# A change to a kernel

A Trainium2 kernel in Tile. Each change is traced through the code before it is run; then its result is given, and at the end why.

## The inputs

From the reference program:

~~~python
kernel_name = 'mk_conv_seq_d2_conv_nchw1024_0b55bf'
~~~

The reference program's inputs, by name, type and shape:

~~~text
x: float32 [4, 1024, 56, 56]
L0_conv_w1: float32 [256, 1024, 1, 1]
L0_conv_b1: float32 [256]
L0_conv_w_off: float32 [18, 256, 3, 3]
L0_conv_b_off: float32 [18]
L0_conv_w2: float32 [256, 256, 3, 3]
L0_conv_b2: float32 [256]
L0_conv_w3: float32 [1024, 256, 1, 1]
L0_conv_b3: float32 [1024]
L1_conv_w1: float32 [256, 1024, 1, 1]
L1_conv_b1: float32 [256]
L1_conv_g1: float32 [256]
L1_conv_be1: float32 [256]
L1_conv_w2: float32 [256, 256, 3, 3]
L1_conv_b2: float32 [256]
L1_conv_g2: float32 [256]
L1_conv_be2: float32 [256]
L1_conv_w3: float32 [1024, 256, 1, 1]
L1_conv_b3: float32 [1024]
L1_conv_g3: float32 [1024]
L1_conv_be3: float32 [1024]
L1_conv_residual_scale: float32 [1]
~~~

## The kernel

This version passes the check below. Parts that the changes do not touch are left out, as marked.

~~~python
from contextlib import ExitStack
import concourse.bass as bass
import concourse.tile as tile
from concourse import mybir
from concourse.masks import make_identity
from concourse._compat import with_exitstack
F32 = mybir.dt.float32
I32 = mybir.dt.int32
AF = mybir.ActivationFunctionType
ALU = mybir.AluOpType
N, CIN, H, W = 4, 1024, 56, 56
CB = 256
KC = CIN // 128
KB = CB // 128
HW = H * W
ROWS = 8
BLK = ROWS * W
NJ = H // ROWS
NB = N * NJ
PW = W + 2
TAPS = 9
OFFS = 2 * TAPS
QUADS = H // 4 // 2
HALF = 4 * QUADS
PIECE = QUADS * W
SEQ = (1, 2, 3, 4, 0, 5)
TARGET = (0, 0, 1, 2, 3, 3)
WIN = (2, 4, 5)
EARLY = (2, 4)
SIZES = (512, 512, 512, 512, 384, 384, 320)
STARTS = [sum(SIZES[:j]) for j in range(NJ)]
NTILES = (HW + 127) // 128
NT = 4
QB = ROWS * PW
QFULL = QB // 128
QREST = QB - QFULL * 128
TPAD = 1
TROWS = PW * (PW - 1) + TPAD
EPS = 1e-5
COLS = {}
_at = 0
for _n, _k in (("a_b1", KB), ("a_b2", KB), ("a_b3", KC),
               ("b1", KB), ("g1", KB), ("be1", KB),
               ("b2", KB), ("g2", KB), ("be2", KB),
               ("b3", KC), ("g3", KC), ("be3", KC)):
    COLS[_n] = _at
    _at += _k
NCOLS = _at
# ... lines 49 to 64 left out
):
    nc = tc.nc
    const = ctx.enter_context(tc.tile_pool(name="const", bufs=1))
    dram = ctx.enter_context(tc.tile_pool(name="dram", bufs=1, space=bass.MemoryType.DRAM))
    x_v = x.rearrange("n (k p) h w -> n p k (h w)", p=128)
    out_v = out.rearrange("n (k p) h w -> n p k (h w)", p=128)
    x1_d = dram.tile([N, CIN, HW], F32, tag="x1_d", name="x1_d")
    x1_v = x1_d.rearrange("n (k p) q -> n p k q", p=128)
    y1_d = dram.tile([N, CB, HW], F32, tag="y1_d", name="y1_d")
    y1_v = y1_d.rearrange("n (k p) q -> n p k q", p=128)
    tables = [
        dram.tile([TROWS, 2, CB], F32, tag=f"table{n}", name=f"table{n}") for n in range(N)
    ]
    ident = const.tile([128, 128], F32, tag="ident", name="ident")
    make_identity(nc, ident)
    ch = const.tile([128, NCOLS], F32, tag="ch", name="ch")
    nc.sync.dma_start(ch, chan)
    def col(name, k):
        c = COLS[name] + k
        return ch[:, c : c + 1]
    def cols(name, k):
        c = COLS[name]
        return ch[:, c : c + k]
    eps_t = const.tile([128, 1], F32, tag="eps", name="eps_t")
    nc.vector.memset(eps_t, EPS)
    y1_stats = const.tile([128, KB, NB * 6], F32, tag="y1_stats", name="y1_stats")
    y2_stats = const.tile([128, KB, 3 + 2 * 4 * 6], F32, tag="y2_stats", name="y2_stats")
    def scale_shift(stats, k, g, be, name):
        mv = const.tile([128, k, 2], F32, tag=f"mv_{name}", name=f"mv_{name}")
        for i in range(k):
            nc.vector.bn_aggr(mv[:, i, :], stats[:, i])
        return scale_shift_of(mv[:, :, 0], mv[:, :, 1], k, g, be, name)
    def scale_shift_of(mean, var, k, g, be, name, bias=None):
        sc = const.tile([128, k], F32, tag=f"sc_{name}", name=f"sc_{name}")
        sh = const.tile([128, k], F32, tag=f"sh_{name}", name=f"sh_{name}")
        nc.scalar.activation(sc, var, AF.Sqrt, bias=eps_t)
# ... lines 101 to 111 left out
    s_t = const.tile([128, 1], F32, tag="s_t", name="s_t")
    nc.sync.dma_start(s_t, res_scale.to_broadcast([128, 1]))
    e_t = const.tile([128, 1], F32, tag="e_t", name="e_t")
    u_t = const.tile([128, 1], F32, tag="u_t", name="u_t")
    d_t = const.tile([128, 1], F32, tag="d_t", name="d_t")
    m_t = const.tile([128, 1], F32, tag="m_t", name="m_t")
    sp = const.tile([128, 1], F32, tag="sp", name="sp")
# ... lines 119 to 136 left out
    with ExitStack() as l0:
        wp = l0.enter_context(tc.tile_pool(name="w_l0", bufs=1))
        l0a = ExitStack()
        wa = l0a.enter_context(tc.tile_pool(name="w_l0a", bufs=1, side="right"))
        xin = l0a.enter_context(tc.tile_pool(name="xin", bufs=4, side="right"))
        worka = l0a.enter_context(tc.tile_pool(name="work_a", bufs=2, side="right"))
        xres = l0.enter_context(tc.tile_pool(name="xres", bufs=2))
        gat = l0.enter_context(tc.tile_pool(name="gat", bufs=8))
        work = l0.enter_context(tc.tile_pool(name="work", bufs=2))
        w3p = l0.enter_context(tc.tile_pool(name="work3", bufs=3))
        per_image = l0.enter_context(tc.tile_pool(name="per_image", bufs=2))
        ps1 = l0.enter_context(tc.tile_pool(name="ps1", bufs=4, space=bass.MemoryType.PSUM))
        ps2 = l0.enter_context(tc.tile_pool(name="ps2", bufs=1, space=bass.MemoryType.PSUM))
        w1 = wa.tile([128, KC, CB], F32, tag="w1", name="w1")
        w1_v = a_w1.rearrange("(k p) o -> p k o", p=128)
        woff_in = wa.tile([128, KB, 3, 96], F32, tag="woff_in", name="woff_in")
        woff = wa.tile([128, KB, 3, 64], F32, tag="woff", name="woff")
        nc.vector.memset(woff, 0.0)
        boff = wp.tile([128, 2 * TAPS], F32, tag="boff", name="boff")
        w2 = wp.tile([128, KB, TAPS, CB], F32, tag="w2", name="w2")
        w3 = wp.tile([128, KB, CIN], F32, tag="w3", name="w3")
        c1w = wp.tile([128, KC, CB], F32, tag="c1w", name="c1w")
        def load_later():
            nc.sync.dma_start(w2, a_w2.rearrange("(h p) t o -> p h t o", p=128))
            nc.sync.dma_start(w3, a_w3.rearrange("(h p) o -> p h o", p=128))
            nc.sync.dma_start(c1w, b_w1.rearrange("(k p) o -> p k o", p=128))
        sel = wp.tile([KB * 3 * OFFS, OFFS], F32, tag="sel", name="sel")
        pos = wp.tile([128, NTILES, TAPS, 2], F32, tag="pos", name="pos")
        pix_i = wp.tile([128, NTILES], I32, tag="pix_i", name="pix_i")
        nc.gpsimd.iota(pix_i, pattern=[[128, NTILES]], base=0, channel_multiplier=1)
        pix = wp.tile([128, NTILES], F32, tag="pix", name="pix")
        nc.vector.tensor_copy(pix, pix_i)
        row = wp.tile([128, NTILES, 2], F32, tag="row", name="row")
        late = wp.tile([128, NTILES], F32, tag="late", name="late")
        nc.vector.tensor_scalar(late, pix, 0.5, 1.0 / W, op0=ALU.add, op1=ALU.mult)
        nc.vector.tensor_copy(pix_i, late)
        nc.vector.tensor_copy(row[:, :, 0], pix_i)
        nc.vector.tensor_tensor(late, row[:, :, 0], late, ALU.is_gt)
        nc.vector.tensor_sub(row[:, :, 0], row[:, :, 0], late)
        nc.vector.scalar_tensor_tensor(
            row[:, :, 1], row[:, :, 0], -float(W), pix, ALU.mult, ALU.add
        )
        for k in range(TAPS):
            for d, step in ((0, k // 3 - 1), (1, k % 3 - 1)):
                nc.vector.tensor_scalar(
                    pos[:, :, k, d], row[:, :, d], float(step), None, op0=ALU.add
                )
        zero = wp.tile([PW + 2, CB], F32, tag="zero", name="zero")
        nc.vector.memset(zero, 0.0)
        def load_zeros():
            for n in range(N):
                for corner, s in enumerate((0, PW)):
                    first_row = PW - s + TPAD
                    for r0, r1 in ((0, first_row), (first_row + H * PW, TROWS)):
                        if r1 > r0:
                            nc.sync.dma_start(tables[n][r0:r1, corner, :], zero[: r1 - r0, :])
        feats = []
        for i in range(2):
            f = wa.tile([128, KB, ROWS, PW], F32, tag=f"feat{i}", name=f"feat{i}")
            nc.vector.memset(f, 0.0)
            feats.append(f)
        offc = wp.tile([KB * 3 * OFFS, NTILES * 128], F32, tag="offc", name="offc")
        nc.vector.memset(offc, 0.0)
        wts, idxs = {}, {}
        xts = {}
        def load_x(n, j):
            for kk in range(0, KC, 2):
                if (n, j) == (0, 0):
                    nc.sync.dma_start(w1[:, kk : kk + 2], w1_v[:, kk : kk + 2])
                xt = xin.tile([128, 2, BLK], F32, tag="xt", name=f"xt_{n}_{j}_{kk}")
                nc.sync.dma_start(xt, x_v[n, :, kk : kk + 2, j * BLK : (j + 1) * BLK])
                xts[n, j, kk] = xt
        def stage_a(n, j):
            b = n * NJ + j
            acc = ps2.tile([128, KB, 512], F32, tag="wide", name=f"acc1_{b}")
            for k in range(KC):
                xt = xts.pop((n, j, k)) if k % 2 == 0 else xt
                for h in range(KB):
                    nc.tensor.matmul(
                        acc[:, h, :BLK],
                        w1[:, k, h * 128 : (h + 1) * 128],
                        xt[:, k % 2, :],
                        start=(k == 0),
                        stop=(k == KC - 1),
                    )
                yield
            if j > 1:
                stage_b(n, j - 2)
            f = feats[b % 2]
            for h in range(KB):
                nc.scalar.activation(
                    f[:, h, :, 1 : 1 + W],
                    acc[:, h, :BLK].rearrange("p (r w) -> p r w", w=W),
                    AF.Relu,
                    bias=col("a_b1", h),
                )
            yield
            pm = ps1.tile([128, BLK], F32, tag="bank", name=f"pm_{b}")
            for kj in range(3):
                for h in range(KB):
                    nc.tensor.matmul(
                        pm[64 * h : 64 * h + 64, :],
                        woff[:, h, kj, :],
# ... lines 240 to 243 left out
            yield
            part = worka.tile([128, BLK], F32, tag="part", name=f"part_{b}")
            nc.vector.tensor_copy(part, pm)
            for ki in range(3):
                y0, y1 = ROWS * j + 1 - ki, ROWS * (j + 1) + 1 - ki
                lo, hi = max(y0, 0), min(y1, H)
                for h in range(KB):
                    to = (3 * h + ki) * OFFS
                    at = 64 * h + ki * OFFS
                    nc.sync.dma_start(
                        offc[to : to + OFFS, lo * W : hi * W],
                        part[at : at + OFFS, (lo - y0) * W : (hi - y0) * W],
                    )
            ft = worka.tile([128, QFULL + 1, CB], F32, tag="ft", name=f"ft_{b}")
            for half in range(2):
                tp = ps1.tile([128, 2, CB], F32, tag="bank", name=f"ftp_{b}_{half}")
                for i in range(2):
                    t = 2 * half + i
                    m = 128 if t < QFULL else QREST
                    for h in range(KB):
                        fv = f[:, h].rearrange("p r w -> p (r w)")
                        nc.tensor.transpose(
                            tp[:m, i, h * 128 : (h + 1) * 128],
                            fv[:, t * 128 : t * 128 + m],
                            ident,
                        )
                yield
                if half == 0:
                    nc.scalar.copy(ft[:, 0:2, :], tp)
                else:
                    nc.scalar.copy(ft[:, 2, :], tp[:, 0, :])
                    nc.scalar.copy(ft[:QREST, 3, :], tp[:QREST, 1, :])
            q = PW * (ROWS * j + 1)
            for corner, s in enumerate((0, PW)):
                r = q - s + TPAD
                nc.scalar.dma_start(
# ... lines 280 to 282 left out
                nc.scalar.dma_start(
                    tables[n][r + QFULL * 128 : r + QB, corner, :], ft[:QREST, QFULL, :]
                )
        def stage_b(n, j):
            if j == 0:
                wts[n] = per_image.tile([128, 4, NTILES, TAPS], F32, tag="wts", name=f"wts_{n}")
                idxs[n] = per_image.tile([128, NTILES, TAPS], I32, tag="idxs", name=f"idxs_{n}")
            t0 = STARTS[j] // 128
            nt = (SIZES[j] + 127) // 128
            ts = slice(t0, t0 + nt)
            po = ps1.tile([128, NT, TAPS, 2], F32, tag="bank", name=f"po_{n}_{j}")[:, :nt]
            for t in range(nt):
                nc.tensor.matmul(
                    po[:, t].rearrange("p k d -> p (k d)"),
                    offc[:, (t0 + t) * 128 : (t0 + t + 1) * 128],
                    sel,
                    start=True,
                    stop=True,
                )
            shape = [128, NT, TAPS, 2]
            o = work.tile(shape, F32, tag="o", name=f"o_{n}_{j}")[:, :nt]
            oi = work.tile(shape, I32, tag="oi", name=f"oi_{n}_{j}")[:, :nt]
            fl = work.tile(shape, F32, tag="fl", name=f"fl_{n}_{j}")[:, :nt]
            hi = work.tile(shape, F32, tag="hi", name=f"hi_{n}_{j}")[:, :nt]
            lo = work.tile(shape, F32, tag="lo", name=f"lo_{n}_{j}")[:, :nt]
            bb = boff.rearrange("p (o c) -> p o c", o=1).to_broadcast([128, nt, 2 * TAPS])
            nc.vector.tensor_tensor(
                o.rearrange("p t k d -> p t (k d)"),
                po.rearrange("p t k d -> p t (k d)"),
                bb,
                ALU.add,
            )
            nc.vector.tensor_add(o, o, pos[:, ts])
            nc.vector.tensor_scalar(o, o, -1.0, float(H), op0=ALU.max, op1=ALU.min)
            nc.vector.tensor_copy(oi, o)
            nc.vector.tensor_scalar(fl, oi, float(H - 1), None, op0=ALU.min)
            nc.vector.tensor_tensor(hi, fl, o, ALU.is_gt)
            nc.vector.tensor_sub(fl, fl, hi)
            nc.vector.tensor_sub(hi, o, fl)
            nc.vector.tensor_scalar(lo, hi, -1.0, 1.0, op0=ALU.mult, op1=ALU.add)
            for corner in range(4):
                wy, wx = (hi if corner % 2 else lo), (hi if corner // 2 else lo)
                nc.vector.tensor_mul(wts[n][:, corner, ts], wy[:, :, :, 0], wx[:, :, :, 1])
            nc.vector.scalar_tensor_tensor(
                o[:, :, :, 0], fl[:, :, :, 0], float(PW), fl[:, :, :, 1], ALU.mult, ALU.add
            )
            nc.vector.tensor_scalar(
                idxs[n][:, ts], o[:, :, :, 0], float(PW + 1 + TPAD), None, op0=ALU.add
            )
        taps = [(n, j, k) for n in range(N) for j in range(NJ) for k in range(TAPS)]
        samples, turned, accs, r2s = {}, {}, {}, {}
        def sample(n, j, k):
            size = SIZES[j]
            for t in range((size + 127) // 128):
                m = min(128, size - t * 128)
                tile_at = STARTS[j] // 128 + t
                g = gat.tile([128, 4 * CB], F32, tag="g", name=f"g_{n}_{j}_{k}_{t}")
                nc.gpsimd.indirect_dma_start(
                    out=g[:m],
                    out_offset=None,
                    in_=tables[n].rearrange("r q c -> r (q c)"),
                    in_offset=bass.IndirectOffsetOnAxis(
                        ap=idxs[n][:m, tile_at, k : k + 1], axis=0
                    ),
                )
                s = w3p.tile([128, CB], F32, tag="s", name=f"s_{n}_{j}_{k}_{t}", bufs=12)
                wt = wts[n][:m, :, tile_at, k : k + 1]
                nc.scalar.activation(s[:m], g[:m, 0:CB], AF.Copy, scale=wt[:, 0])
                for corner in range(1, 4):
                    nc.vector.scalar_tensor_tensor(
                        s[:m],
                        g[:m, corner * CB : (corner + 1) * CB],
                        wt[:, corner],
                        s[:m],
                        ALU.mult,
                        ALU.add,
                    )
                samples[n, j, k, t] = s
        def turn(n, j, k):
            size = SIZES[j]
            sts = w3p.tile([128, KB, 512], F32, tag="sts", name=f"sts_{n}_{j}_{k}", bufs=2)
            banks = [
                ps1.tile([128, 512], F32, tag="bank", name=f"stp_{n}_{j}_{k}_{h}")
                for h in range(KB)
            ]
            for t in range((size + 127) // 128):
                m = min(128, size - t * 128)
                s = samples.pop((n, j, k, t))
                for h in range(KB):
                    nc.tensor.transpose(
                        banks[h][:, t * 128 : t * 128 + m],
                        s[:m, h * 128 : (h + 1) * 128],
                        ident[:m, :m],
                    )
            for h in range(KB):
                nc.scalar.copy(sts[:, h, :size], banks[h][:, :size])
            turned[n, j, k] = sts
        def tap(n, j, k):
            size = SIZES[j]
            if k == 0:
                accs[n, j] = ps2.tile([128, KB, 512], F32, tag="tap", name=f"acc2_{n}_{j}")
            acc, sts = accs[n, j], turned.pop((n, j, k))
            for o in range(KB):
                for h in range(KB):
                    nc.tensor.matmul(
                        acc[:, o, :size],
                        w2[:, h, k, o * 128 : (o + 1) * 128],
                        sts[:, h, :size],
                        start=(k == 0 and h == 0),
                        stop=(k == TAPS - 1 and h == KB - 1),
                    )
            if k == TAPS - 1:
                r2 = work.tile([128, KB, 512], F32, tag="r2", name=f"r2_{n}_{j}")
                for o in range(KB):
                    nc.scalar.activation(
                        r2[:, o, :size], acc[:, o, :size], AF.Relu, bias=col("a_b2", o)
                    )
                r2s[n, j] = r2
        def stage_c(n, j):
            b = n * NJ + j
            size = SIZES[j]
            blk = slice(STARTS[j], STARTS[j] + size)
            r2 = r2s.pop((n, j))
            acc3 = ps2.tile([128, KB, 512], F32, tag="wide", name=f"acc3_{b}")
            def first(k, x1t):
                for h in range(KB):
                    nc.tensor.matmul(
                        acc3[:, h, :size],
                        c1w[:, k, h * 128 : (h + 1) * 128],
                        x1t,
                        start=(k == 0),
                        stop=(k == KC - 1),
                    )
            def load(kk):
                xr = xres.tile([128, 2, 512], F32, tag="xr", name=f"xr_{b}_{kk}")[
                    :, :, :size
                ]
                nc.sync.dma_start(xr, x_v[n, :, kk : kk + 2, blk])
                return xr
            late = []
            xrs = [load(0)]
            for kk in range(0, KC, 2):
                if kk + 2 < KC:
                    xrs.append(load(kk + 2))
                xr = xrs[kk // 2]
                x1t = w3p.tile([128, 2, 512], F32, tag="x1t", name=f"x1t_{b}_{kk}")[:, :, :size]
                for d in range(2):
                    k = kk + d
                    pr = ps1.tile([128, 512], F32, tag="bank", name=f"pr_{b}_{k}")[:, :size]
                    for h in range(KB):
                        nc.tensor.matmul(
                            pr,
                            w3[:, h, k * 128 : (k + 1) * 128],
                            r2[:, h, :size],
                            start=(h == 0),
                            stop=(h == KB - 1),
                        )
                    nc.vector.scalar_tensor_tensor(
                        x1t[:, d, :], pr, col("a_b3", k), xr[:, d, :], ALU.add, ALU.add
                    )
                    nc.scalar.activation(x1t[:, d, :], x1t[:, d, :], AF.Relu)
                    late.append((k, x1t[:, d, :]))
                    yield
                    if len(late) > 1:
                        first(*late.pop(0))
                        yield
                nc.scalar.dma_start(x1_v[n, :, kk : kk + 2, blk], x1t)
            for args in late:
                first(*args)
            y1 = work.tile([128, KB, 512], F32, tag="y1", name=f"y1_{b}")[:, :, :size]
            for h in range(KB):
                nc.scalar.activation(
                    y1[:, h, :], acc3[:, h, :size], AF.Identity, bias=col("b1", h)
                )
                nc.vector.bn_stats(y1_stats[:, h, b * 6 : b * 6 + 6], y1[:, h, :])
            nc.scalar.dma_start(y1_v[n, :, :, blk], y1)
            yield
        def features(n, j):
            yield from stage_a(n, j)
        def last_positions(n):
            for j in (NJ - 2, NJ - 1):
                stage_b(n, j)
                yield
        def filters():
            pool = l1.enter_context(tc.tile_pool(name="filters", bufs=1, side="right"))
            for p in range(6):
                u.append(pool.tile([128, KB, 3, CB], F32, tag=f"u{p}", name=f"u{p}"))
            rows = b_w2.rearrange("(h p) (i j) o -> i p h j o", p=128, j=3)
            for i, t in ((0, u[0]), (2, u[5]), (1, u[3])):
                nc.sync.dma_start(t, rows[i])
            first_rows.append(
                pool.tile([128, KB, HALF + 2, W], F32, tag="rows", name="rows")
            )
            raw_rows(first_rows[0][:, :, : HALF + 1], 0, 0)
            yield
            w_0, u1, u2, u3, u4, w_2 = (t.rearrange("p h j o -> p (h j o)") for t in u)
            stt = nc.vector.scalar_tensor_tensor
            nc.vector.tensor_add(u1, w_0, w_2)
            yield
            nc.vector.tensor_sub(u2, u3, u1)
            yield
            nc.vector.tensor_add(u1, u3, u1)
            yield
            nc.vector.tensor_scalar_mul(u2, u2, 1.0 / 6)
            nc.vector.tensor_scalar_mul(u1, u1, -1.0 / 6)
            yield
            stt(u4, w_2, 4.0, w_0, ALU.mult, ALU.add)
            yield
            stt(u3, u3, 2.0, u4, ALU.mult, ALU.add)
            yield
            stt(u4, u4, 2.0, u3, ALU.mult, ALU.subtract)
            yield
            nc.vector.tensor_scalar_mul(u3, u3, 1.0 / 24)
            nc.vector.tensor_scalar_mul(u4, u4, 1.0 / 24)
            yield
            nc.vector.tensor_scalar_mul(w_0, w_0, 0.25)
            yield
            for p in EARLY:
                us[p] = pool.tile([128, KB, CB], F32, tag=f"us{p}", name=f"us{p}")
                yield from column_filters(p)
        def column_filters(p):
            w_0, w_1, w_2 = (u[p][:, :, j] for j in range(3))
            nc.vector.tensor_add(us[p], w_0, w_2)
            yield
            nc.vector.tensor_add(w_1, w_1, us[p])
            nc.vector.tensor_scalar_mul(w_1, w_1, 0.5)
            yield
            nc.vector.tensor_sub(us[p], us[p], w_1)
            yield
        def raw_rows(to, n, half):
            lo = HALF * half
            for h in range(KB):
                nc.sync.dma_start(
                    to[:, h].rearrange("p r w -> p (r w)"),
                    y1_v[n, :, h, lo * W : (lo + HALF + 1 - half) * W],
                )
        load_x(0, 0)
        nc.sync.dma_start(woff_in, a_woff.rearrange("(h p) j m -> p h j m", p=128))
        for h in range(KB):
            nc.vector.tensor_copy(
                woff[:, h, :, : 3 * OFFS].rearrange("p j (i c) -> p j i c", c=OFFS),
                woff_in[:, h].rearrange("p j (i c) -> p j i c", c=32)[:, :, :, :OFFS],
            )
        for i in range(KB * 3):
            nc.sync.dma_start(sel[i * OFFS : (i + 1) * OFFS, :], ident[:OFFS, :OFFS])
        nc.sync.dma_start(boff, a_boff.to_broadcast([128, 2 * TAPS]))
        for j in range(NJ):
            if j + 1 < NJ:
                load_x(0, j + 1)
            elif N > 1:
                load_x(1, 0)
            for _ in features(0, j):
                pass
            if j == 1:
                load_later()
            if j == 3:
                load_zeros()
        ahead = iter(taps)
        sample(*next(ahead))
        sample(*next(ahead))
        turn(*taps[0])
        pieces, done, of = [], 0, 1
        for i, (n, j, k) in enumerate(taps):
            if k == 0:
                pieces = [last_positions(n)] if j == 0 else []
                if n + 1 < N:
                    pieces.append(features(n + 1, j))
                if n or j:
                    pieces.append(stage_c(*((n, j - 1) if j else (n - 1, NJ - 1))))
                left = (12 if n + 1 < N else 0) + (17 if n or j else 0) + (2 if j == 0 else 0)
                if (n, j) == (N - 1, 1):
                    l0a.close()
                    pieces.append(filters())
                    left += 10 + 3 * len(EARLY)
            nxt = next(ahead, None)
            if nxt is not None:
                sample(*nxt)
            if i + 1 < len(taps):
                turn(*taps[i + 1])
            tap(n, j, k)
            if k == 4 and n + 1 < N:
                m, l = (n + 1, j + 1) if j + 1 < NJ else (n + 2, 0)
                if m < N:
                    load_x(m, l)
            take = -(-left // (TAPS - k))
            left -= take
            while pieces and (take > 0 or k == TAPS - 1):
                if next(pieces[0], pieces) is pieces:
                    pieces.pop(0)
                else:
                    take -= 1
        for _ in stage_c(N - 1, NJ - 1):
            pass
    sc1, sh1 = scale_shift(y1_stats, KB, cols("g1", KB), cols("be1", KB), "bn1")
    y2p = ctx.enter_context(tc.tile_pool(name="y2", bufs=1))
    y2 = [y2p.tile([128, KB, HW], F32, tag=f"y2_{n}", name=f"y2_{n}") for n in range(N)]
    with l1:
        psq = l1.enter_context(tc.tile_pool(name="psq", bufs=4, space=bass.MemoryType.PSUM))
        psb = l1.enter_context(tc.tile_pool(name="psb", bufs=4, space=bass.MemoryType.PSUM))
        wino = l1.enter_context(tc.tile_pool(name="wino", bufs=1))
        stt = nc.vector.scalar_tensor_tensor
        v, vs = [], []
        for p in range(6):
            t = wino.tile([128, QUADS, KB, PW], F32, tag=f"v{p}", name=f"v{p}")
            for side in (0, PW - 1):
                nc.gpsimd.memset(t[:, :, :, side : side + 1], 0.0)
            v.append(t)
            width = W if p in WIN else PW // 2
            vs.append(wino.tile([128, QUADS, KB, width], F32, tag=f"vs{p}", name=f"vs{p}"))
        for p in range(6):
            if p not in us:
                us[p] = wino.tile([128, KB, CB], F32, tag=f"us{p}", name=f"us{p}")
        sum_t = wino.tile([128, KB, QUADS, W], F32, tag="sum_t", name="sum_t")
        far_t = wino.tile([128, KB, QUADS, W], F32, tag="far_t", name="far_t")
        parts = [(n, half) for n in range(N) for half in range(2)]
        def by_rows(flat):
            return flat.rearrange("p (r h w) -> p r h w", h=KB, w=W)
        rows_t = first_rows[0]
        size = (HALF + 2) * KB * W
        first_d = by_rows(y2[N - 2].rearrange("p h q -> p (h q)")[:, :size])
        next_d = by_rows(rows_t.rearrange("p h r w -> p (h r w)"))
        edge = wino.tile([128, KB, W], F32, tag="edge", name="edge")
        def load(i):
            n, half = parts[i]
            d = next_d if i else first_d
            pieces = []
            if i == 0:
                for h in range(KB):
                    pieces.append((d[:, 1:, h, :], rows_t[:, h, : HALF + 1, :], h))
            else:
                lo = HALF * half
                land = y2[N - 1].rearrange("p h (r w) -> p h r w", w=W)[
                    :, :, lo : lo + HALF + 1 - half
                ]
                if half:
                    nc.sync.dma_start(edge, y1_v[n, :, :, (lo - 1) * W : lo * W])
                raw_rows(land, n, half)
                for h in range(KB):
                    if half:
                        pieces.append((d[:, 0, h, :], edge[:, h], h))
                    pieces.append((d[:, 1 : 1 + HALF + 1 - half, h, :], land[:, h], h))
            nc.gpsimd.memset(d[:, HALF + 1 if half else 0], 0.0)
            for to, of, h in pieces:
                for e in range(2):
                    c = slice(e * (W // 2), (e + 1) * (W // 2))
                    nc.scalar.activation(
                        to[..., c],
                        of[..., 1 - e : W : 2],
                        AF.Relu,
                        bias=sh1[:, h : h + 1],
                        scale=sc1[:, h : h + 1],
                    )
            return d
        def inputs(i, d, ps):
# ... lines 637 to 640 left out
            for hs in [slice(h, h + 1) for h in range(KB)] if i == 0 else [slice(0, KB)]:
                def row(r):
                    return d[:, r : r + 4 * (QUADS - 1) + 1 : 4, hs, :]
                def of(p):
                    return v[p][:, :, hs, 1 : 1 + W]
                if len(ps) == 2:
# ... lines 647 to 676 left out
        def rows_of(n, half, r):
            t = y2[n].rearrange("p o (r w) -> p o r w", w=W)
            r0 = HALF * half + r
            return t[:, :, r0 : r0 + 4 * (QUADS - 1) + 1 : 4, :]
        def halves(i, p):
            n, half = parts[i]
            to = rows_of(n, half, TARGET[p])
            return to[:, :, :, 0:W:2], to[:, :, :, 1:W:2]
        def bank(pool, tag, i, p, width):
            t = pool.tile([128, 512], F32, tag=tag, name=f"{tag}{p}_{i}")
            return t[:, : KB * QUADS * width].rearrange("p (o r c) -> p o r c", o=KB, c=width)
        def products(ps, terms, first=False, last=False, alone=False):
            for o in range(KB):
                of = slice(o * 128, (o + 1) * 128)
# ... lines 691 to 723 left out
        def middle(i, p, q):
            if p in WIN:
                even, _ = halves(i, p)
                products(q, [(u[p][:, :, 1], vs[p][..., :half_w])])
                nc.scalar.copy(even, q)
# ... lines 729 to 746 left out
            def stats(k):
                if i in ENDS:
                    for o in range(KB):
                        at = 3 + (ENDS.index(i) * 4 + k) * 6
                        nc.vector.bn_stats(y2_stats[:, o, at : at + 6], r[k][:, o])
# ... lines 752 to 771 left out
        ENDS = (0, len(parts) - 1)
        between = len(parts) - 2
        CUTS = 2
        moved = wino.tile([128, 2, KB, between * CUTS], F32, tag="moved", name="moved")
        mv_0 = wino.tile([128, KB, 2], F32, tag="mv_0", name="mv_0")
        away = wino.tile([128, KB], F32, tag="away", name="away")
        passed = wino.tile([128, HALF * W // CUTS], F32, tag="passed", name="passed")
        in_sum = wino.tile([128, 2, KB], F32, tag="in_sum", name="in_sum")
        def reference():
            for o in range(KB):
                nc.vector.bn_aggr(mv_0[:, o, :], y2_stats[:, o, 3 : 3 + 4 * 6])
            nc.vector.tensor_scalar_mul(away, mv_0[:, :, 0], -1.0)
# ... lines 784 to 799 left out
        def gather():
            count = float(between * HALF * W)
            whole = y2_stats[:, :, 0:3]
            nc.vector.tensor_reduce(in_sum, moved, mybir.AxisListType.X, ALU.add)
            nc.vector.memset(whole[:, :, 0], count)
            stt(whole[:, :, 1], in_sum[:, 0], 1.0 / count, mv_0[:, :, 0], ALU.mult, ALU.add)
            nc.vector.tensor_mul(in_sum[:, 0], in_sum[:, 0], in_sum[:, 0])
            stt(
                whole[:, :, 2], in_sum[:, 0], -1.0 / count, in_sum[:, 1], ALU.mult, ALU.add
            )
# ... lines 810 to 818 left out
        before, passing = None, iter(())
# ... lines 820 to 841 left out
    ps2 = ctx.enter_context(tc.tile_pool(name="ps2_l1", bufs=1, space=bass.MemoryType.PSUM))
    ps1 = ctx.enter_context(tc.tile_pool(name="ps1_l1", bufs=6, space=bass.MemoryType.PSUM))
    fin = ctx.enter_context(tc.tile_pool(name="fin", bufs=10))
    c3w = fin.tile([128, KB, CIN], F32, tag="c3w", name="c3w", bufs=1)
    nc.sync.dma_start(c3w, b_w3.rearrange("(h p) o -> p h o", p=128))
    def wide(n, j, k, name):
        pz = ps1.tile([128, BLK], F32, tag="bank", name=f"{name}_{n}_{j}_{k}")
        for h in range(KB):
            nc.tensor.matmul(
                pz,
                c3w[:, h, k * 128 : (k + 1) * 128],
                y2[n][:, h, j * BLK : (j + 1) * BLK],
                start=(h == 0),
                stop=(h == KB - 1),
            )
        return pz
    stat = ctx.enter_context(tc.tile_pool(name="stat", bufs=1))
    gram = stat.tile([128, KB, KB, 128], F32, tag="gram", name="gram")
    both = stat.tile([128, KB, 2], F32, tag="both", name="both")
    ref, dev = both[:, :, 0], both[:, :, 1]
    ref_all = stat.tile([128, CB], F32, tag="ref_all", name="ref_all")
    ones = stat.tile([128, 1], F32, tag="ones", name="ones")
    nc.vector.memset(ones, 1.0)
    prod = stat.tile([128, KB, CIN], F32, tag="prod", name="prod")
    mom = stat.tile([128, 3, KC], F32, tag="mom", name="mom")
    chunks = [(n, at, min(128, HW - at)) for n in range(N) for at in range(0, HW, 128)]
    with ExitStack() as l2:
        pixp = l2.enter_context(tc.tile_pool(name="pixels", bufs=3))
        acc_g = ps2.tile([128, KB, 512], F32, tag="acc", name="acc_g")
        def pixels(i):
            tp = ps1.tile([128, 2, CB], F32, tag="bank", name=f"tp_{i}")
            for c, (n, at, m) in enumerate(chunks[i : i + 2]):
                for h in range(KB):
                    nc.tensor.transpose(
                        tp[:m, c, h * 128 : (h + 1) * 128], y2[n][:, h, at : at + m], ident
                    )
            yt = pixp.tile([128, 2, CB + 1], F32, tag="ytp", name=f"ytp_{i}")
            return tp, yt
        def centred(i, tp, yt):
            nc.gpsimd.memset(yt[:, :, CB : CB + 1], 1.0)
            ms = [m for _, _, m in chunks[i : i + 2]]
            for c in range(2) if min(ms) < 128 else (slice(0, 2),):
                m = ms[c] if isinstance(c, int) else 128
                of = ref_all if isinstance(c, int) else (
                    ref_all.rearrange("p (o c) -> p o c", o=1).to_broadcast([128, 2, CB])
                )
                nc.vector.tensor_tensor(yt[:m, c, :CB], tp[:m, c, :], of[:m], ALU.subtract)
        def moments(i, yt):
            for c, (n, at, m) in enumerate(chunks[i : i + 2]):
                for h in range(KB):
                    nc.tensor.matmul(
                        acc_g[:, h, : CB + 1 - h * 128],
                        yt[:m, c, h * 128 : (h + 1) * 128],
                        yt[:m, c, h * 128 :],
                        start=(i == 0 and c == 0),
                        stop=(i + c == len(chunks) - 1),
                    )
        def relu(n, at, to):
            for h in range(KB):
                ys = y2[n][:, h, at:to]
                nc.scalar.activation(
                    ys, ys, AF.Relu, bias=sh2[:, h : h + 1], scale=sc2[:, h : h + 1]
                )
# ... lines 905 to 907 left out
        first = ps1.tile([128, 512], F32, tag="bank", name="first")
# ... lines 909 to 917 left out
        done = 1
        before = None
# ... lines 920 to 939 left out
        def ahead(count):
            for _ in range(count):
                j, k = divmod(len(raw), KC)
                t = stat.tile([128, BLK], F32, tag=f"raw{j}_{k}", name=f"raw_{j}_{k}")
                nc.scalar.copy(t, wide(0, j, k, "pa"))
                raw[0, j, k] = t
        ahead(1)
        mirror = ps1.tile([128, 512], F32, tag="bank", name="mirror")
# ... lines 948 to 950 left out
        pm3 = ps1.tile([128, KC, 3], F32, tag="bank", name="pm3")
        def sums(k, at, of, by):
            for h in range(KB):
                nc.tensor.matmul(
                    pm3[:, k, at],
                    of[:, h, k * 128 : (k + 1) * 128],
                    ones if by is None else by[:, h],
                    start=(h == 0),
                    stop=(h == KB - 1),
                )
        for half in range(2):
            for h in range(KB):
                pg = ps1.tile([128, 512], F32, tag="bank", name=f"pg_{h}_{half}")
# ... lines 964 to 985 left out
    for n in range(N):
        for j in range(NJ):
            blk = slice(j * BLK, (j + 1) * BLK)
            for kk in range(0, KC, 2):
                x1t = fin.tile([128, 2, BLK], F32, tag="x1f", name=f"x1f_{n}_{j}_{kk}")
# ... lines 991 to 1009 left out
def kernel(**inputs):
# ... lines 1011 to 1015 left out
    def per_channel(v):
        return v.reshape(-1, 128).T
    A, B = "L0_conv_", "L1_conv_"
# ... lines 1019 to 1042 left out
    for name, v in laid.items():
        v = _np.ascontiguousarray(v)
        arrays[f"in_{name}_dram"] = v
        args.append(
            nc.dram_tensor(
# ... lines 1048 to 1050 left out
    args.append(nc.dram_tensor("out_0_dram", (N, CIN, H, W), F32, kind="ExternalOutput").ap())
# ... lines 1052 to 1056 left out
~~~

## The check

Each version is built for the chip and then run in the instruction-level simulator with its race detector on. The run must end, and the outputs must be finite and agree with the reference within bounds. A version can fail by a data race, a semaphore race, a deadlock, NaN or inf, wrong values, a read of memory that it has not written, or a refusal by the build. The simulator fills memory that was never written with NaN and refuses most reads of bytes that still belong to an earlier tile. Tile gives a tile its slot at its first write; tiles of one tag take their slots in the order in which the code first writes them, while other ready work may be reordered; a deadlock over slots is found when the kernel is built. The race detector takes semaphore waits and drains, with what follows from them, as order. Queue order serves between TensorE's matmuls and transposes, except in the row-tile case below; on another engine it does not order a compute instruction's write after an earlier compute instruction's read, whatever the distance. It also counts as data races, when nothing orders them, two engines on one PSUM bank and 32-partition quadrant, reads included; two matmuls from different row tiles of one tiling mode into one bank and quadrant; and two Pool instructions in which different Q7 cores both read or both write the same 16 partitions, the cores being counted from each operand's start partition. A wait on an engine's compute instruction covers its earlier compute instructions. Most reads of SBUF or PSUM bytes last written under another tensor's name are refused, padding included.

## Change 1, to the kernel above

~~~diff
--- before.py
+++ after.py
@@ -31,6 +31,8 @@
 STARTS = [sum(SIZES[:j]) for j in range(NJ)]
 NTILES = (HW + 127) // 128
 NT = 4
+R2S = 5
+X1S = 6
 QB = ROWS * PW
 QFULL = QB // 128
 QREST = QB - QFULL * 128
@@ -160,7 +162,6 @@
             nc.sync.dma_start(w2, a_w2.rearrange("(h p) t o -> p h t o", p=128))
             nc.sync.dma_start(w3, a_w3.rearrange("(h p) o -> p h o", p=128))
             nc.sync.dma_start(c1w, b_w1.rearrange("(k p) o -> p k o", p=128))
-        sel = wp.tile([KB * 3 * OFFS, OFFS], F32, tag="sel", name="sel")
         pos = wp.tile([128, NTILES, TAPS, 2], F32, tag="pos", name="pos")
         pix_i = wp.tile([128, NTILES], I32, tag="pix_i", name="pix_i")
         nc.gpsimd.iota(pix_i, pattern=[[128, NTILES]], base=0, channel_multiplier=1)
@@ -199,13 +200,14 @@
         nc.vector.memset(offc, 0.0)
         wts, idxs = {}, {}
         xts = {}
-        def load_x(n, j):
-            for kk in range(0, KC, 2):
-                if (n, j) == (0, 0):
-                    nc.sync.dma_start(w1[:, kk : kk + 2], w1_v[:, kk : kk + 2])
-                xt = xin.tile([128, 2, BLK], F32, tag="xt", name=f"xt_{n}_{j}_{kk}")
-                nc.sync.dma_start(xt, x_v[n, :, kk : kk + 2, j * BLK : (j + 1) * BLK])
-                xts[n, j, kk] = xt
+        def load_x(n, j, kk):
+            if n == N:
+                return
+            if (n, j) == (0, 0):
+                nc.sync.dma_start(w1[:, kk : kk + 2], w1_v[:, kk : kk + 2])
+            xt = xin.tile([128, 2, BLK], F32, tag="xt", name=f"xt_{n}_{j}_{kk}")
+            nc.sync.dma_start(xt, x_v[n, :, kk : kk + 2, j * BLK : (j + 1) * BLK])
+            xts[n, j, kk] = xt
         def stage_a(n, j):
             b = n * NJ + j
             acc = ps2.tile([128, KB, 512], F32, tag="wide", name=f"acc1_{b}")
@@ -219,9 +221,9 @@
                         start=(k == 0),
                         stop=(k == KC - 1),
                     )
-                yield
-            if j > 1:
-                stage_b(n, j - 2)
+                if k % 2:
+                    load_x(*((n, j + 1) if j + 1 < NJ else (n + 1, 0)), k - 1)
+                yield KB * BLK
             f = feats[b % 2]
             for h in range(KB):
                 nc.scalar.activation(
@@ -230,7 +232,9 @@
                     AF.Relu,
                     bias=col("a_b1", h),
                 )
-            yield
+            if j > 1:
+                yield from stage_b(n, j - 2)
+            yield None
             pm = ps1.tile([128, BLK], F32, tag="bank", name=f"pm_{b}")
             for kj in range(3):
                 for h in range(KB):
@@ -241,7 +245,7 @@
                         start=(kj == 0),
                         stop=(kj == 2),
                     )
-            yield
+            yield 3 * BLK
             part = worka.tile([128, BLK], F32, tag="part", name=f"part_{b}")
             nc.vector.tensor_copy(part, pm)
             for ki in range(3):
@@ -267,7 +271,7 @@
                             fv[:, t * 128 : t * 128 + m],
                             ident,
                         )
-                yield
+                yield CB
                 if half == 0:
                     nc.scalar.copy(ft[:, 0:2, :], tp)
                 else:
@@ -276,11 +280,11 @@
             q = PW * (ROWS * j + 1)
             for corner, s in enumerate((0, PW)):
                 r = q - s + TPAD
-                nc.scalar.dma_start(
+                nc.sync.dma_start(
                     tables[n][r : r + QFULL * 128, corner, :].rearrange("(t p) c -> p t c", p=128),
                     ft[:, :QFULL, :],
                 )
-                nc.scalar.dma_start(
+                nc.sync.dma_start(
                     tables[n][r + QFULL * 128 : r + QB, corner, :], ft[:QREST, QFULL, :]
                 )
         def stage_b(n, j):
@@ -290,26 +294,25 @@
             t0 = STARTS[j] // 128
             nt = (SIZES[j] + 127) // 128
             ts = slice(t0, t0 + nt)
-            po = ps1.tile([128, NT, TAPS, 2], F32, tag="bank", name=f"po_{n}_{j}")[:, :nt]
+            rows = KB * 3 * OFFS
+            po = ps1.tile([128, NT, rows], F32, tag="bank", name=f"po_{n}_{j}")[:, :nt]
             for t in range(nt):
-                nc.tensor.matmul(
-                    po[:, t].rearrange("p k d -> p (k d)"),
+                nc.tensor.transpose(
+                    po[:, t],
                     offc[:, (t0 + t) * 128 : (t0 + t + 1) * 128],
-                    sel,
-                    start=True,
-                    stop=True,
-                )
+                    ident[:rows, :rows],
+                )
+            yield nt * 128
             shape = [128, NT, TAPS, 2]
             o = work.tile(shape, F32, tag="o", name=f"o_{n}_{j}")[:, :nt]
             oi = work.tile(shape, I32, tag="oi", name=f"oi_{n}_{j}")[:, :nt]
             fl = work.tile(shape, F32, tag="fl", name=f"fl_{n}_{j}")[:, :nt]
             hi = work.tile(shape, F32, tag="hi", name=f"hi_{n}_{j}")[:, :nt]
             lo = work.tile(shape, F32, tag="lo", name=f"lo_{n}_{j}")[:, :nt]
-            bb = boff.rearrange("p (o c) -> p o c", o=1).to_broadcast([128, nt, 2 * TAPS])
-            nc.vector.tensor_tensor(
+            nc.vector.tensor_reduce(
                 o.rearrange("p t k d -> p t (k d)"),
-                po.rearrange("p t k d -> p t (k d)"),
-                bb,
+                po.rearrange("p t (i c) -> p t c i", c=OFFS),
+                mybir.AxisListType.X,
                 ALU.add,
             )
             nc.vector.tensor_add(o, o, pos[:, ts])
@@ -392,7 +395,7 @@
                         stop=(k == TAPS - 1 and h == KB - 1),
                     )
             if k == TAPS - 1:
-                r2 = work.tile([128, KB, 512], F32, tag="r2", name=f"r2_{n}_{j}")
+                r2 = work.tile([128, KB, 512], F32, tag="r2", name=f"r2_{n}_{j}", bufs=R2S)
                 for o in range(KB):
                     nc.scalar.activation(
                         r2[:, o, :size], acc[:, o, :size], AF.Relu, bias=col("a_b2", o)
@@ -425,9 +428,10 @@
                 if kk + 2 < KC:
                     xrs.append(load(kk + 2))
                 xr = xrs[kk // 2]
-                x1t = w3p.tile([128, 2, 512], F32, tag="x1t", name=f"x1t_{b}_{kk}")[:, :, :size]
                 for d in range(2):
                     k = kk + d
+                    x1t = w3p.tile([128, 512], F32, tag="x1t", name=f"x1t_{b}_{k}", bufs=X1S)
+                    x1t = x1t[:, :size]
                     pr = ps1.tile([128, 512], F32, tag="bank", name=f"pr_{b}_{k}")[:, :size]
                     for h in range(KB):
                         nc.tensor.matmul(
@@ -438,31 +442,28 @@
                             stop=(h == KB - 1),
                         )
                     nc.vector.scalar_tensor_tensor(
-                        x1t[:, d, :], pr, col("a_b3", k), xr[:, d, :], ALU.add, ALU.add
-                    )
-                    nc.scalar.activation(x1t[:, d, :], x1t[:, d, :], AF.Relu)
-                    late.append((k, x1t[:, d, :]))
-                    yield
-                    if len(late) > 1:
+                        x1t, pr, col("a_b3", k), xr[:, d, :], ALU.add, ALU.add
+                    )
+                    nc.scalar.activation(x1t, x1t, AF.Relu)
+                    nc.sync.dma_start(x1_v[n, :, k, blk], x1t)
+                    late.append((k, x1t))
+                    yield KB * size
+                    if len(late) > 2:
                         first(*late.pop(0))
-                        yield
-                nc.scalar.dma_start(x1_v[n, :, kk : kk + 2, blk], x1t)
+                        yield KB * size
             for args in late:
                 first(*args)
-            y1 = work.tile([128, KB, 512], F32, tag="y1", name=f"y1_{b}")[:, :, :size]
+                yield KB * size
             for h in range(KB):
-                nc.scalar.activation(
-                    y1[:, h, :], acc3[:, h, :size], AF.Identity, bias=col("b1", h)
-                )
-                nc.vector.bn_stats(y1_stats[:, h, b * 6 : b * 6 + 6], y1[:, h, :])
-            nc.scalar.dma_start(y1_v[n, :, :, blk], y1)
-            yield
-        def features(n, j):
-            yield from stage_a(n, j)
+                y1 = w3p.tile([128, 512], F32, tag="x1t", name=f"y1_{b}_{h}", bufs=X1S)
+                y1 = y1[:, :size]
+                nc.scalar.activation(y1, acc3[:, h, :size], AF.Identity, bias=col("b1", h))
+                nc.vector.bn_stats(y1_stats[:, h, b * 6 : b * 6 + 6], y1)
+                nc.sync.dma_start(y1_v[n, :, h, blk], y1)
+            yield None
         def last_positions(n):
             for j in (NJ - 2, NJ - 1):
-                stage_b(n, j)
-                yield
+                yield from stage_b(n, j)
         def filters():
             pool = l1.enter_context(tc.tile_pool(name="filters", bufs=1, side="right"))
             for p in range(6):
@@ -516,63 +517,89 @@
                     to[:, h].rearrange("p r w -> p (r w)"),
                     y1_v[n, :, h, lo * W : (lo + HALF + 1 - half) * W],
                 )
-        load_x(0, 0)
+        for kk in range(0, KC, 2):
+            load_x(0, 0, kk)
         nc.sync.dma_start(woff_in, a_woff.rearrange("(h p) j m -> p h j m", p=128))
         for h in range(KB):
             nc.vector.tensor_copy(
                 woff[:, h, :, : 3 * OFFS].rearrange("p j (i c) -> p j i c", c=OFFS),
                 woff_in[:, h].rearrange("p j (i c) -> p j i c", c=32)[:, :, :, :OFFS],
             )
-        for i in range(KB * 3):
-            nc.sync.dma_start(sel[i * OFFS : (i + 1) * OFFS, :], ident[:OFFS, :OFFS])
         nc.sync.dma_start(boff, a_boff.to_broadcast([128, 2 * TAPS]))
+        nc.vector.tensor_tensor(
+            pos.rearrange("p t k d -> p t (k d)"),
+            pos.rearrange("p t k d -> p t (k d)"),
+            boff.rearrange("p (o c) -> p o c", o=1).to_broadcast([128, NTILES, 2 * TAPS]),
+            ALU.add,
+        )
         for j in range(NJ):
-            if j + 1 < NJ:
-                load_x(0, j + 1)
-            elif N > 1:
-                load_x(1, 0)
-            for _ in features(0, j):
+            for _ in stage_a(0, j):
                 pass
             if j == 1:
                 load_later()
             if j == 3:
                 load_zeros()
+        first_ones = [(n, j) for n in range(1, N) for j in range(NJ)]
+        last_ones = []
+        share = (
+            len(first_ones) * (KB * KC * BLK + 3 * BLK + 2 * CB + NT * 128)
+            + (N * HW - SIZES[-1]) * 2 * KB * KC
+        ) / (N * HW * TAPS)
+        running = []
+        def due(n, j, k):
+            if n + 1 == N or (j, k) != (NJ - 1, TAPS - 3):
+                return False
+            return (first_ones and first_ones[0][0] == n + 1) or stage in running
+        def next_stage(n, passed):
+            if first_ones and first_ones[0][0] == n + 1:
+                if first_ones[0][1] <= passed * (NJ + 1) or not last_ones:
+                    running.append(stage_a(*first_ones.pop(0)))
+                    return running[-1]
+            if last_ones:
+                return stage_c(*last_ones.pop(0))
+            return None
         ahead = iter(taps)
         sample(*next(ahead))
         sample(*next(ahead))
         turn(*taps[0])
-        pieces, done, of = [], 0, 1
+        stage, extra, budget = None, None, 0.0
         for i, (n, j, k) in enumerate(taps):
-            if k == 0:
-                pieces = [last_positions(n)] if j == 0 else []
-                if n + 1 < N:
-                    pieces.append(features(n + 1, j))
-                if n or j:
-                    pieces.append(stage_c(*((n, j - 1) if j else (n - 1, NJ - 1))))
-                left = (12 if n + 1 < N else 0) + (17 if n or j else 0) + (2 if j == 0 else 0)
-                if (n, j) == (N - 1, 1):
-                    l0a.close()
-                    pieces.append(filters())
-                    left += 10 + 3 * len(EARLY)
             nxt = next(ahead, None)
             if nxt is not None:
                 sample(*nxt)
             if i + 1 < len(taps):
                 turn(*taps[i + 1])
             tap(n, j, k)
-            if k == 4 and n + 1 < N:
-                m, l = (n + 1, j + 1) if j + 1 < NJ else (n + 2, 0)
-                if m < N:
-                    load_x(m, l)
-            take = -(-left // (TAPS - k))
-            left -= take
-            while pieces and (take > 0 or k == TAPS - 1):
-                if next(pieces[0], pieces) is pieces:
-                    pieces.pop(0)
+            if k == TAPS - 1:
+                last_ones.append((n, j))
+            if (j, k) == (0, 0):
+                waiting = last_positions(n)
+            if (n, j, k) == (N - 1, 1, 0):
+                l0a.close()
+                extra = filters()
+            if extra and k in (1, 4, 7):
+                next(extra, None)
+            budget += share * SIZES[j]
+            passed = (STARTS[j] + SIZES[j] * k / TAPS) / HW
+            while budget > 0 or due(n, j, k):
+                stage = stage or waiting or next_stage(n, passed)
+                if stage is None:
+                    break
+                cost = next(stage, 0)
+                if cost == 0:
+                    if stage is waiting:
+                        waiting = None
+                    stage = None
+                elif cost is None:
+                    if not due(n, j, k):
+                        break
                 else:
-                    take -= 1
-        for _ in stage_c(N - 1, NJ - 1):
-            pass
+                    budget -= cost
+        while last_ones or stage:
+            stage = stage or stage_c(*last_ones.pop(0))
+            for _ in stage:
+                pass
+            stage = None
     sc1, sh1 = scale_shift(y1_stats, KB, cols("g1", KB), cols("be1", KB), "bn1")
     y2p = ctx.enter_context(tc.tile_pool(name="y2", bufs=1))
     y2 = [y2p.tile([128, KB, HW], F32, tag=f"y2_{n}", name=f"y2_{n}") for n in range(N)]
~~~

### Trace

1. The diff, in order.
 - Constants `R2S = 5` and `X1S = 6` are added.
 - `sel` (tile and its DMAs) is removed.
 - `load_x` handles one `kk` and is called from `stage_a` after odd k (tag `xt`, 4 slots).
 - `stage_b` becomes a generator, run after the `feats` ReLU. Yields now carry costs.
 - The table stores move from the scalar queue to sync.
 - `po` becomes [128, 4, 108], filled by transposes and summed by `tensor_reduce`. `boff` is folded into `pos`.
 - `r2` gets 5 slots. `x1t` becomes [128, 512] with 6 slots, shared with `y1`, whose old tag in `work` goes.
 - The main loop becomes a budgeted scheduler with `due`, `next_stage`, `waiting` and `extra`.

2. `load_x`. At k=1 of `stage_a(0,0)` the matmuls of k=0 and k=1 have read `xt_0_0_0`, and then `load_x(0, 1, 0)` asks for the fifth `xt`. It takes that first slot, whose readers are already written. At k=7 of (0,6) it loads (1,0,6). For (3,6) the argument n+1 equals N, and `if n == N: return` closes it. `w1` is still loaded by the four calls `load_x(0, 0, kk)`.

3. `po`. KB*3*OFFS = 108 and 4*108*4 = 1728 bytes, so it fits one 2 KiB bank. Each transpose takes `offc` [108, 128] with `ident[:108, :108]` and writes [128, 108]. All 128 output partitions are written for each t below nt. `offc` was zeroed and has 25*128 = 3200 columns. The last piece has t0 = 22 and nt = 3, which ends at tile 25.

4. The reduction. The view `"p t (i c) -> p t c i"` is [128, nt, 18, 6], and X sums the six strips. `sel` was six stacked 18x18 identities, so the sums agree. VectorE reads one PSUM tensor and writes fp32 to SBUF, which is legal. `boff` is added once to all 25 tiles of `pos`, after its DMA and before the first `stage_b`. The value differs only by rounding order.

5. Could held banks lock up? `share` is (21*9536 + 12224*32)/112896, about 5.24. A tap therefore adds 2682 at size 512 and 1676 at size 320. The largest cost is 1024, so a held `po` or `pm` waits about one tap, during which `turn` takes two of the four `bank` slots. The reduce depends only on `po`. PSUM is 4 banks for `bank`, 2 for `wide` and 2 for `tap`, in all 8. `wide` has one owner at a time, since a new stage starts only when `stage` is None.

6. Are positions ready before sampling? At iteration (n, 6, 6) the tap sampled is (n, 6, 8), and at (n, 6, 7) it is (n+1, 0, 0). `due` can be true only at (NJ-1, TAPS-3), for n+1 < N, and there it would keep the loop going until image n+1's `stage_a` has ended, tables included. There `passed` is about 0.966, and times 8 gives 7.7, so every remaining j up to 6 is eligible. `last_positions(n)` is set at (n, 0, 0) and comes before any new `stage_a`, so `offc`'s tail is read before image n+1 overwrites it.

7. How many `r2` tiles are live? In image 0, tile 0 spends 24138 on `last_positions(0)`, A0, A1 and part of A2. Tile 1 ends A2, runs C0 (16384) and starts A3. Tile 3 ends A4, runs C2 and starts A5. Tile 6 ends C4 and starts C5. The queue stays at one or two entries plus the running stage, below five. Slot order is not the trouble here.

8. `x1t`. `late` holds at most three before `first(*late.pop(0))`, and six slots cover that with the DMA out. The two `y1` tiles come after the last `first`. `extra` is stepped at k = 1, 4, 7 from (3, 1) on, 18 steps for 16 yields, so `filters` is completed. Image 0's y1 is stored long before.

9. Space is changed: `r2` grows by 3*4096 = 12288, `y1` gives back 8192, and `x1t` stays 12288 (6*2048 against 3*4096). Net growth is about 4 KiB. Does it fit when `filters` opens inside `l0`, after `l0a.close()`? Bytes per partition, unpadded:
 - `w_l0`: boff 72, w2 18432, w3 8192, c1w 8192, pos 1800, pix_i 100, pix 100, row 200, late 100, zero 1024, offc 12800. Sum 51012.
 - `xres` 2*4096 = 8192. `gat` 8*4096 = 32768.
 - `work`: five tags * 2 * 288 = 2880, and r2 5*4096 = 20480. Sum 23360.
 - `work3`: s 12288, sts 8192, x1t 12288. Sum 32768.
 - `per_image`: 2*(3600 + 900) = 9000.
 - Left side: 157100.
 - `filters`: u 6*6144 = 36864, rows 2*30*56*4 = 13440, us 2*2048 = 4096. Sum 54400.
 - Both: 211500.

10. Permanent tiles: `ident` 512, `ch` 48*4 = 192, `y1_stats` 1344, `y2_stats` 2*51*4 = 408, that is 2456 before the small ones. The total is at least 213956. The Trainium skill's SBUF page gives 224 KiB active less 16 KiB of DMA scratch, about 208 KiB or 212992 bytes. The total is over by at least 964 bytes, and padding adds to that.

11. The old version at the same place: 157100 - 4096 + 72 + 54400 + 2456 = 209932, which fits with some 3 KiB left for small tiles and padding. So the count agrees with the old version passing, and the extra 4 KiB crosses the line. Could something on the left have been released by then? `work`, `work3`, `xres`, `gat` and `w_l0` are entered on `l0`, which is still open; only `l0a` is closed.

12. Before that point, with `l0a` open: the right side is w1 8192, woff_in 2304, woff 1536, feats 7424, xin 14336 and worka 11776, in all 45568. The left 157100 plus this and 2456 gives 205124, which fits. The overflow appears only with `filters`, at (3, 1).

13. Weighing. The scheduling, slots, shapes and ordering close. The space sum does not: five `r2` slots leave too little room for the `filters` pool beside the open `l0` pools. The margin is about 1 KiB and the limit is stated as approximate, which is the remaining doubt. The forecast is that the build refuses the kernel for lack of SBUF.

Verdict before the run: the build refuses it (chance of passing: 25 in 100).

### Result

The version was refused by the build.

~~~text
ValueError: Not enough space for pool "filters" with 53.125 kb per partition, max_allocated=0 in MemoryType.SB. There was 51.3125 kb per partition left
  Pool allocated at kernel.py:468
  line 1080, in kernel: deform_bottleneck_then_bn_bottleneck(tc, *args)
~~~

## Trying a fix

Steps 9 to 11 found this: pool "filters" needs 53.125 kb, their 54400 bytes, and 51.3125 kb is left, short by 1856 bytes. Dropping one 2048-byte `x1t` slot supplies that; `R2S = 4` might leave too few slots for the late `r2` backlog.

~~~diff
--- before.py
+++ after.py
@@ -33,5 +33,5 @@
 NT = 4
 R2S = 5
-X1S = 6
+X1S = 5
 QB = ROWS * PW
 QFULL = QB // 128
~~~

The room rises to 54592 bytes against 54400, leaving 192. With five slots, `late` and the new tile still need at most three, and each reused slot has its readers and store issued earlier, the `y1` tiles included. Image 2 can hold five `r2` tiles near its end, which `R2S = 5` covers. The remaining risk is a race or ordering fault in the new scheduler that the build refusal hid. Chance of passing: 82 in 100.

The patched version passed the check.

The run confirms that one slot fewer makes room for the pool and that five `x1t` slots suffice in the simulator; the patched version was not run on a chip. Whether `R2S = 4` leaves too few slots was not tested. The patch cures the fault for the check, as the space is really released. It gives up one of the six slots that the change set. A slot of `gat` was another place to take space.

## Why change 1 failed

Pools open together share each partition's bytes, so a pool opened late gets only what the open ones leave. `l0a.close()` gives back the right side alone; `work` and `w3p` keep theirs. Before the change `r2` had two slots, and the same request fitted: net growth is 12288 less 8192 for the old `y1` tag and 96 for `sel` (72 padded to a multiple of 32), that is 4000 bytes, and without it some 2144 would have stayed spare.

On a chip. The build refuses this version, so no program exists and nothing reaches a chip.

The trace in hindsight. The forecast was right. Steps 9 and 10 decided it, and their 54400 holds. The 964 bytes were a floor; the real shortage, 1856, settles the doubt over the approximate limit.

Two steps hold false words. Step 5: "The largest cost is 1024"; `yield 3 * BLK` is 1344. Step 7: tile 1 "starts A3"; at (0, 1, 8) `last_ones.append((n, j))` comes before the loop and `passed * (NJ + 1)` is about 2.47, below 3, so C1 starts. Its words on tile 3, "ends A4, runs C2 and starts A5", fail too: by the budget C2 starts at (0, 2, 8), A4 starts only after it at (0, 3, 6), and A4 ends and A5 starts in tile 4. Its count "one or two entries plus the running stage, below five" holds for image 0 but not later: at (2, 6, 8) `last_ones` holds (2, 3) to (2, 6) while C2 runs, so five `r2` tiles are live and `R2S = 5` has no slot spare. The patched version keeps `R2S = 5` and this scheduler and passes, so none of these slips hid a fault that the check finds. No deciding step rested on left-out lines.

To carry over. When a change adds slots to a tag in a pool that stays open, add up in bytes every pool open at the latest large allocation, here `filters` after `l0a.close()`, and set tags removed against slots gained.
